# A change to a kernel

A Trainium2 kernel in raw Bass. Each change is traced through the code before it is run; then its result is given, and at the end why.

## The inputs

From the reference program:

~~~python
kernel_name = 'mk_xattn_ffn_d2_seqx_r4_43a457'
~~~

The reference program's inputs, by name, type and shape:

~~~text
x: float32 [16, 256, 256]
ctx_1024: float32 [16, 256, 256]
L0_xattn_igate_w: float32 [8, 768]
L0_xattn_igate_b: float32 [8]
L0_xattn_fgate_w: float32 [8, 768]
L0_xattn_fgate_b: float32 [8]
L0_xattn_ln_scale: float32 [256]
L0_ffn_gate_w: float32 [16, 256]
L0_ffn_Wg: float32 [16, 512, 256]
L0_ffn_Wu: float32 [16, 512, 256]
L0_ffn_Wd: float32 [16, 256, 512]
L0_ffn_Ws_g: float32 [512, 256]
L0_ffn_Ws_u: float32 [512, 256]
L0_ffn_Ws_d: float32 [256, 512]
L1_ffn_Wg: float32 [256, 8]
L1_ffn_bg: float32 [8]
L1_ffn_W1: float32 [8, 256, 1024]
L1_ffn_b1: float32 [8, 1024]
L1_ffn_W2: float32 [8, 1024, 256]
L1_ffn_b2: float32 [8, 256]
L1_ffn_gamma: float32 [256]
L1_ffn_beta: float32 [256]
~~~

## The kernel

This version passes the check below. Parts that the changes do not touch are left out, as marked.

~~~python
import numpy as np
import concourse.bass as bass
from concourse import mybir
from contextlib import ExitStack
FP = mybir.dt.float32
BF = mybir.dt.bfloat16
U32 = mybir.dt.uint32
I32 = mybir.dt.int32
FR = mybir.dt.float32r
ALU = mybir.AluOpType
ACT = mybir.ActivationFunctionType
AX = mybir.AxisListType
B, S, D, NH = 16, 256, 256, 8
N = B * S
E0, F0, CAP = 16, 512, 32
E1, H1 = 8, 1024
NT = N // 128
TS = 256
TILES = (2 * N + E1 * (TS - 1)) // TS
# ... lines 20 to 26 stand in the diff
    def up(self, *key, by=1):
        self.n += by
        self.at[key] = self.n
        return self.sem, by
    def of(self, *key):
        if not self.end:
            return self.sem, 1
        return self.sem, self.at[key]
    def all(self):
        return self.sem, self.end or 1
class Bank:
    def __init__(self, t):
        self.t, self.until = t, None
    def take(self, sig, *key):
        was, self.until = self.until, (sig, key)
        return was[0].of(*was[1]) if was else None
class Turns:
    def __init__(self, banks):
        self.banks, self.i, self.got = banks, -1, {}
    def take(self, use, sig, *key):
# ... lines 47 to 49 left out
        return bank.t, bank.take(sig, *key)
    def of(self, *use):
        return self.got.get(use, self.banks[0].t)
# ... lines 53 to 59 left out
def build(nc, A, out):
    ctx = ExitStack()
    with ctx:
        sigs = []
        def sig(name):
            s = Sig(ctx.enter_context(nc.semaphore(name)))
            sigs.append(s)
            return s
        def ring(name, n):
            return [sig(f"{name}{i}") for i in range(n)]
# ... lines 70 to 72 left out
        dH = dram("dH", [N, D])
        dACC = dram("dACC", [N, D])
        dZ = dram("dZ", [N + TS, D])
        dSL = dram("dSL", [SLROWS, 16])
        dOUT = dram("dOUT", [N + TS, D])
# ... lines 78 to 81 left out
        def in_turn(bs):
            turns.append(Turns(bs))
# ... lines 84 to 87 left out
            def sb(self, name, shape, dt=FP):
                return self.st.enter_context(nc.sbuf_tensor(name, shape, dt))
            def ring(self, name, n, shape, dt=FP):
                return [self.sb(f"{name}{i}", shape, dt) for i in range(n)]
        def rows(b):
            return slice(256 * b, 256 * b + 256)
        def by_chunk(t):
            return t.rearrange("(c p) d -> p c d", p=128)
        def to_all(a, n):
            return a.rearrange("(a n) -> a n", a=1).to_broadcast([128, n])
# ... lines 98 to 107 left out
        const_g = sig("const_pool")
# ... lines 109 to 116 left out
        pint = M1.sb("pint", [128, 2], I32)
# ... lines 118 to 155 left out
        gw_ld, small_ld, ws_ld, rw_ld = sig("gate_w_loaded"), sig("small_loaded"), sig("shared_w_loaded"), sig("router_w_loaded")
# ... lines 157 to 160 left out
        nM_st = sig("max_stored")
# ... lines 162 to 164 left out
        pe_prep, pe_att = sig("pe_prep"), sig("pe_attend")
        pe_tail, pe_ffn = sig("pe_tail"), sig("pe_shared")
        v_w, a_w = sig("dve_weights"), sig("act_weights")
        v_prep, v_att, v_tail = sig("dve_prep"), sig("dve_attend"), sig("dve_tail")
        v_ffn, v_rt = sig("dve_shared"), sig("dve_route")
        a_prep, a_att, a_tail = sig("act_prep"), sig("act_attend"), sig("act_tail")
        a_ffn, a_rt = sig("act_shared"), sig("act_route")
        g_prep, g_att, g_tail, g_ffn = sig("pool_prep"), sig("pool_attend"), sig("pool_tail"), sig("pool_shared")
# ... lines 173 to 184 left out
        def pe_stage1(pe):
# ... lines 186 to 196 left out
            def gates(g):
                bank, was = misc.take(("gate", g), v_prep, "rows", g)
# ... lines 199 to 280 left out
            def up(p, f, m):
                if p or f:
                    pe.wait_ge(*(a_ffn.of("gelu", *prev(p, f)) if m == 0 else v_ffn.of("gf", *prev(p, f))))
                if f == 0 and m == 0:
                    pe.wait_ge(*v_tail.of(2 * p + 1, "Hl"))
                    if p == 0:
                        pe.wait_ge(*v_w.of("ws", 2))
                n = 0
                for w, x in ((wsh, Hh), (wsh, Hl), (wsl, Hh)):
                    for k in range(2):
                        ins = pe.matmul(banks[4 + m].t[:, :], w[:, m, 512 * k + 128 * f:512 * k + 128 * f + 128],
                                        x[p % 2][:, k, :], start=n == 0, stop=n == 5)
                        n += 1
                ins.then_inc(*pe_ffn.up("up", p, f, m))
# ... lines 295 to 402 left out
        def dve_stage1(v):
# ... lines 404 to 416 left out
            def norm_q(b):
                s = qsm[b % 2]
                v.wait_ge(*g_prep.of("r", b))
                for c in range(2):
                    ins = v.tensor_scalar(xp[b % 4][:, c, :], xp[b % 4][:, c, :], s[:, c, 6:7], s[:, c, 8:9], ALU.subtract, ALU.mult)
                ins.then_inc(*v_prep.up("q", b))
            def forget_1(g):
                v.wait_ge(*pe_prep.of("gate", g))
                if g == 0:
                    v.wait_ge(*small_ld.all())
                bank = misc.of("gate", g)
                v.tensor_scalar(r_z[:, :], bank[:, 256:512], gb[:, 1:2], None, ALU.add).then_inc(*v_prep.up("z0", g))
                v.tensor_scalar(r_ig[:, :], bank[:, 0:256], gb[:, 0:1], None, ALU.add).then_inc(*v_prep.up("rows", g))
                v.wait_ge(*v_prep.of("z0", g))
                v.scalar_tensor_tensor(out=r_e[:, :], in0=r_z[:, :], scalar=-1.0, in1=r_z[:, :],
                                       op0=ALU.mult, op1=ALU.min).then_inc(*v_prep.up("e", g))
            def forget_2(g):
# ... lines 434 to 437 left out
                v.tensor_tensor_scan(r_cs[:, :], ones[:, 0:256], r_z[:, :], 0.0, ALU.mult, ALU.add).then_inc(*v_prep.up("cs", g))
# ... lines 439 to 443 left out
                v.tensor_scalar(r_nM[:, :], r_M[:, :], -1.0, None, ALU.mult).then_inc(*v_prep.up("nM", g))
                v.tensor_tensor(r_t[:, :], r_cs[:, :], r_M[:, :], ALU.add).then_inc(*v_prep.up("t", g))
            def weigh_scores(b, c):
# ... lines 447 to 449 left out
                for k in range(2):
                    s0 = 256 * c + 128 * k
                    d = Dm[b % 2][:, c, 4 * k:4 * k + 4, :]
                    v.tensor_tensor(d, quad[:, :, s0:s0 + 128], d, ALU.mult).then_inc(*v_att.up("C", b, c, k))
            def mask_state(b):
                v.wait_ge(*pe_att.of("KV", b))
                v.tensor_tensor(KV[b % 2][:, :, :, :], quad[:, 2, 0:264].rearrange("p (k h d) -> p k h d", k=2, h=4),
                                hm4[:, :].unsqueeze(1).unsqueeze(3).to_broadcast([128, 2, 4, 33]), ALU.mult).then_inc(*v_att.up("KV", b))
            def add_state(b):
                v.wait_ge(*pe_att.of("qKV", b))
                o = Oo[b % 2][:, 1, :, :]
                v.tensor_tensor(o, quad[:, 3, 0:264].rearrange("p (h d) -> p h d", h=8),
                                cols[b // 4 % 2][:, 5, heads(b)].unsqueeze(2).to_broadcast([128, 8, 33]), ALU.mult).then_inc(*v_att.up("O", b))
# ... lines 463 to 465 left out
            def tail_heads(b):
# ... lines 467 to 469 left out
                v.scalar_tensor_tensor(out=n_[:, 0, :, :], in0=o[:, :, :, 32], scalar=-1.0, in1=o[:, :, :, 32],
                                       op0=ALU.mult, op1=ALU.max).then_inc(*v_tail.up(b, "abs"))
# ... lines 472 to 477 left out
                v.tensor_tensor(h1[b % 2][:, :, :].rearrange("p c (h d) -> p (c h) d", h=8),
                                o[:, :, :, :].rearrange("p c h d -> p (c h) d")[:, :, 0:32],
                                n_[:, 0, :, :].rearrange("p c h -> p (c h)").unsqueeze(2).to_broadcast([128, 16, 32]),
                                ALU.mult).then_inc(*v_tail.up(b, "h"))
# ... lines 482 to 492 left out
                for c in range(2):
                    ins = v.scalar_tensor_tensor(out=h1[b % 2][:, c, :], in0=h1[b % 2][:, c, :], scalar=s[:, 0, c, 6:7],
                                                 in1=lns[:, :], op0=ALU.subtract, op1=ALU.mult)
                ins.then_inc(*v_tail.up(b, "hw"))
            def tail_residual(b):
# ... lines 498 to 501 left out
                for c in range(2):
                    ins = v.scalar_tensor_tensor(out=x1[b % 6][:, c, :], in0=h1[b % 2][:, c, :], scalar=s[:, 0, c, 8:9],
                                                 in1=xr[b % 2][:, c, :], op0=ALU.mult, op1=ALU.add)
# ... lines 505 to 513 left out
            def tail_norm(b):
# ... lines 515 to 519 left out
                for c in range(2):
                    ins = v.tensor_scalar(Ht[b % 2][:, c, :], x1[b % 6][:, c, :], s[:, 1, c, 6:7], s[:, 1, c, 8:9], ALU.subtract, ALU.mult)
# ... lines 522 to 527 left out
            def gate_up(p, f):
# ... lines 529 to 532 left out
                v.tensor_tensor(gf[:, :], gs[f % 2][:, :], banks[5].t[:, :], ALU.mult).then_inc(*v_ffn.up("gf", p, f))
            def add_down(p, tt):
                sum_down(v, p, tt)
            def route_max(r):
# ... lines 537 to 542 left out
                v.tensor_tensor(l3, l3, sm1[:, :].unsqueeze(2).to_broadcast([128, 16, E0]), ALU.subtract).then_inc(*v_rt.up("sub", r))
            def route_prob(r):
# ... lines 545 to 550 left out
                v.tensor_tensor(l3, l3, sm1[:, :].unsqueeze(2).to_broadcast([128, 16, E0]), ALU.mult).then_inc(*v_rt.up("prob", r))
            def route_pick(r, rounds=range(4)):
# ... lines 553 to 558 left out
                v.tensor_scalar(bof[:, :], pint[:, 1:2], float(2048 * r), None, ALU.add)
# ... lines 560 to 583 left out
            def gate_weights():
                v.wait_ge(*gw_ld.all())
# ... lines 586 to 588 left out
            def other_weights():
                v.wait_ge(*rw_ld.all())
# ... lines 591 to 693 left out
        def act_stage1(a):
# ... lines 695 to 778 left out
            for s in STEPS1:
# ... lines 780 to 819 left out
                else:
# ... lines 821 to 832 left out
                    if s == -3:
                        for m in range(3):
                            a.wait_ge(*ws_ld.all())
# ... lines 836 to 848 left out
        def pool_stage1(g):
# ... lines 850 to 854 left out
            g.iota(pint[:, 0:1], [[0, 1]], base=0, channel_multiplier=1).then_inc(*const_g.up("pint"))
# ... lines 856 to 859 left out
            g.affine_select(out=ident[:, :], in_=ident[:, :], compare_op=ALU.not_equal, fill=1.0,
                            base=0, pattern=[[-1, 128]], channel_multiplier=1).then_inc(*const_g.up("id"))
            g.affine_select(out=hm4[:, :], in_=ones[:, 0:4], compare_op=ALU.is_ge, fill=0.0,
                            base=0, pattern=[[-32, 4]], channel_multiplier=1).then_inc(*const_g.up("hm0"))
            g.affine_select(out=tri[:, :], in_=ones[:, 0:128], compare_op=ALU.is_ge, fill=0.0,
                            base=0, pattern=[[1, 128]], channel_multiplier=-1).then_inc(*const_g.up("tri"))
            g.wait_ge(*const_g.of("hm0"))
            g.affine_select(out=hm4[:, :], in_=hm4[:, :], compare_op=ALU.is_ge, fill=0.0,
                            base=31, pattern=[[32, 4]], channel_multiplier=-1)
            g.affine_select(out=stri[:, :], in_=ones[:, 0:128], compare_op=ALU.is_gt, fill=0.0,
                            base=0, pattern=[[1, 128]], channel_multiplier=-1).then_inc(*const_g.up("stri"))
            def rsqrt(s, sig_, what, b):
                g.tensor_scalar(s[:, :, 9:10], s[:, :, 7:8], EPS, None, ALU.add).then_inc(*sig_.up(what + "+", b))
                g.wait_ge(*sig_.of(what + "+", b))
                g.tensor_tensor(s[:, :, 8:9], s[:, :, 9:10], mhalf[:, :].unsqueeze(1).to_broadcast([128, 2, 1]),
# ... lines 875 to 878 left out
            def weigh_v(b):
# ... lines 880 to 883 left out
                g.tensor_tensor(wV[b % 2][:, :, :], V[b % 2][:, 0, :, :],
                                cols[b // 4 % 2][:, 4, heads(b)].unsqueeze(2).to_broadcast([128, 8, 33]), ALU.mult).then_inc(*g_att.up("wV", b))
            def causal(b, c):
# ... lines 887 to 889 left out
                g.affine_select(out=m, in_=m, compare_op=ALU.is_ge, fill=-1e30, base=0,
                                pattern=[[0, NH], [1, 128]], channel_multiplier=-1).then_inc(*g_att.up("M", b, c))
# ... lines 892 to 932 left out
        def sp_stage1(sp):
            def x_in(b):
                if b >= 4:
                    sp.wait_ge(*pe_prep.of("q", b - 4))
                sp.dma_start(xp[b % 4][:, :, :], by_chunk(A["x"][rows(b), :])).then_inc(*xp_ld[b % 4].up(b, by=16))
            def ctxT_in(b):
                if b >= 8:
                    sp.wait_ge(*pe_att.of("S", b - 8))
                sp.dma_start(cT[b % 8][:, :, :], A["ctxT"][:, rows(b)].rearrange("(k p) t -> p k t", p=128)
                             ).then_inc(*cT_ld[b % 8].up(b, by=16))
            def ctx_in(b):
                if b >= 2:
                    sp.wait_ge(*pe_att.of("KV", b - 2))
                sp.dma_start(cb[b % 2][:, :, :], by_chunk(A["ctx"][rows(b), :])).then_inc(*cb_ld[b % 2].up(b, by=16))
            def residual_in(b):
                if b >= 2:
                    sp.wait_ge(*v_tail.of(b - 2, "x1"))
                sp.dma_start(xr[b % 2][:, :, :], by_chunk(A["x"][rows(b), :])).then_inc(*xr_ld[b % 2].up(b, by=16))
# ... lines 951 to 961 left out
            def h_out(b):
                sp.wait_ge(*v_tail.of(b, "Ht"))
                sp.dma_start(by_chunk(dH[rows(b), :]), Ht[b % 2][:, :, :]).then_inc(*H_st[b % 2].up(b, by=16))
# ... lines 965 to 1017 left out
            for s in (*acc_st, *H_st):
                sp.wait_ge(*s.all())
        M1.st.close()
        M3 = Mem()
        W1 = M3.sb("W1", [128, E1, 2, H1])
        M2 = Mem()
        wraw = [M2.ring(f"wraw{m}", (2, 2, 1)[m], [128, 1024]) for m in range(3)]
        ewh = [M2.ring(f"ewh{m}", 2, [128, 1024], FR) for m in range(3)]
        ewl = [M2.ring(f"ewl{m}", 2, [128, 1024], FR) for m in range(3)]
        xe = M2.ring("xe", 2, [128, 4, D])
        xeh = M2.ring("xeh", 2, [128, 2, 512], FR)
        xel = M2.ring("xel", 2, [128, 2, 512], FR)
        eg = M2.ring("eg", 2, [128, 512])
        egf = M2.ring("egf", 2, [128, 512])
# ... lines 1032 to 1037 stand in the diff
        w1_ld = sig("w1_loaded")
        pe_ex, v_ex, a_ex = sig("pe_expert"), sig("dve_expert"), sig("act_expert")
        tb_ex = in_turn(banks[4:6])
        yb_ex = in_turn(banks[6:8])
        g0_ld = ring("first_x_gathered", 4)
        BPS = ((0,), (1,), (2, 3), ())
# ... lines 1044 to 1052 left out
            def up(x, f, m):
                bank = banks[2 * m + f % 2]
                was = bank.take(*((a_ex, "gelu", x, f) if m == 0 else (v_ex, "gf", x, f)))
                if was:
                    pe.wait_ge(*was)
                if f == 0:
                    pe.wait_ge(*v_ex.of("w", x, m))
                if f == 0 and m == 0:
                    pe.wait_ge(*v_ex.of("xl", x, 3))
                n = 0
                for a_, b_ in ((ewh, xeh), (ewl, xeh), (ewh, xel)):
                    for k in range(2):
                        ins = pe.matmul(bank.t[:, :], a_[m][x % 2][:, 512 * k + 128 * f:512 * k + 128 * f + 128],
                                        b_[x % 2][:, k, :], start=n == 0, stop=n == 5)
                        n += 1
                ins.then_inc(*pe_ex.up("up", x, f, m))
# ... lines 1069 to 1094 left out
        def dve_stage2(v):
# ... lines 1096 to 1104 left out
            def gate_up(x, f):
                v.wait_ge(*a_ex.of("gelu", x, f))
                v.wait_ge(*pe_ex.of("up", x, f, 1))
                v.tensor_tensor(egf[f % 2][:, :], eg[f % 2][:, :], banks[2 + f % 2].t[:, :], ALU.mult).then_inc(*v_ex.up("gf", x, f))
# ... lines 1109 to 1117 left out
            for x in range(E0):
                for f in range(4):
                    gate_up(x, f)
                    h_low(x, f)
                    if x + 1 < E0:
                        for bp in BPS[f]:
                            x_low(x + 1, bp)
                        if f < 2:
# ... lines 1126 to 1131 stand in the diff
                a.wait_ge(*ew_ld[m][x % len(wraw[m])].of(x))
                if x >= 2:
                    a.wait_ge(*pe_ex.of(*(("up", x - 2, 3, m) if m < 2 else ("dn", x - 2, 3))))
                a.copy(ewh[m][x % 2][:, :], raw[:, :]).then_inc(*a_ex.up("w", x, m))
            def x_high(x, bp):
                a.wait_ge(*pe_ex.of("x", x, bp))
# ... lines 1138 to 1175 left out
        def pool_stage2(g):
# ... lines 1177 to 1188 left out
                                     in_=ye[x % 2][:, tt, :], in_offset=None, compute_op=ALU.add).then_inc(*sc_st[tt].up(x, by=16))
            g.wait_ge(*v_rt.of("idx", 1))
            for s in H_st:
                g.wait_ge(*s.all())
            gather(0)
            gather(1)
# ... lines 1195 to 1200 stand in the diff
        def expert_w_in(sp, x, m):
            ring_ = len(wraw[m])
            if x >= ring_:
                sp.wait_ge(*v_ex.of("w", x - ring_, m))
            sp.dma_start(wraw[m][x % ring_][:, :].rearrange("p (k f) -> p k f", k=4 if m == 2 else 2),
                         A[("Wg", "Wu", "Wd")[m]][x].rearrange("(k p) f -> p k f", p=128)
                         ).then_inc(*ew_ld[m][x % ring_].up(x, by=16))
        def sp_stage2(sp):
            def w_load(x, m):
                expert_w_in(sp, x, m)
            w_load(1, 2)
            for x in range(E0):
# ... lines 1213 to 1218 stand in the diff
                    w_load(x + 2, 2)
        M2.st.close()
        FULL, PARTS = 2 * N // TS, E1 - 1
        VISITS = FULL + PARTS
# ... lines 1223 to 1230 stand in the diff
        gam = M6.sb("gam", [128, D])
        bet = M6.sb("bet", [128, D])
        M4 = Mem()
        before = M4.sb("before", [128, NT + 1, 8])
        rt3 = M4.ring("rt3", 2, [128, 5, 4, 8])
        c3T = M4.ring("c3T", 2, [128, 2, 512])
        mask3 = M4.sb("mask3", [128, 3, 128])
# ... lines 1238 to 1245 stand in the diff
        ti = M4.sb("ti", [128, FULL], I32)
        t256 = M4.sb("t256", [128, FULL])
        S3 = M4.ring("S3", 4, [128, 3, 128])
        x2 = M4.ring("x2", 4, [128, 4, D])
        z3 = M4.ring("z3", 3, [128, 4, D])
        Q3 = M4.ring("Q3", 2, [128, 4, D])
        zT = M4.ring("zT", 2, [128, 2, 512])
        xsm = M4.ring("xsm", 2, [128, 4, 16])
        zsm = M4.ring("zsm", 2, [128, 4, 16])
        en = M4.ring("en", 3, [128, 4, 2, 16])
        lg3 = M4.ring("lg3", 2, [128, 4, 8])
        v8 = M4.sb("v8", [128, 4, 8])
        i8 = M4.sb("i8", [128, 4, 8], U32)
        po = M4.ring("po", 3, [128, 4, 2], U32)
        cn = M4.sb("cn", [128, 6, 8])
        lo, hi, ov, key, own, val = (Q3[n // 4][:, n % 4, :].rearrange("p (t x) -> p t x", x=8) for n in range(6))
        code = M4.sb("code", [128, VISITS])
        codi = M4.sb("codi", [128, VISITS], I32)
# ... lines 1264 to 1270 stand in the diff
        z_st = ring("z_stored", 3)
        sx_st = ring("slots_written", 3)
        pe_l1, v_l1, a_l1, g_l1 = sig("pe_linear"), sig("dve_linear"), sig("act_linear"), sig("pool_linear")
        v_r3, c3_g = sig("dve_top2"), sig("pool_tables")
        sb3, qb3, tb3 = in_turn(banks[0:2]), in_turn(banks[2:4]), in_turn(banks[4:6])
        PAIRS = B // 2
        STEPS = range(PAIRS + 3)
        def at(j):
            return j if 0 <= j < PAIRS else None
# ... lines 1280 to 1283 left out
        def pe_stage3(pe):
# ... lines 1285 to 1317 left out
            def logits(j):
# ... lines 1319 to 1321 left out
                if j == 0:
                    pe.wait_ge(*r3_ld.all())
# ... lines 1324 to 1328 left out
            def places(j):
                was = banks[7].take(v_r3, j, "place")
                if was:
                    pe.wait_ge(*was)
                pe.wait_ge(*v_r3.of(j, "sums3"))
                pe.matmul(banks[7].t[:, 0:32], stri[:, :], rt3[j % 2][:, 3, :, :], start=True, stop=False)
                pe.matmul(banks[7].t[:, 0:32], ones[:, 0:128], before[:, 4 * j:4 * j + 4, :], start=False, stop=True).then_inc(*pe_l1.up("r", j))
# ... lines 1336 to 1346 stand in the diff
                if at(i + 1) is not None:
                    own_scores(2 * i + 2)
                    own_scores(2 * i + 3)
                if at(i - 2) is not None:
                    logits(i - 2)
            was = banks[6].take(v_r3, "cnt")
            pe.wait_ge(*was)
# ... lines 1354 to 1370 stand in the diff
                    v.wait_ge(*pe_l1.of("Q", b - 4))
                v.tensor_tensor(S3[b % 4][:, :, :], sb3.of(b)[:, 0:384].rearrange("p (m s) -> p m s", m=3),
                                mask3[:, :, :], ALU.mult).then_inc(*v_l1.up("S", b))
            def stats(s, t, to, j):
                for c in range(4):
# ... lines 1376 to 1383 left out
            def shift(s, to, j):
# ... lines 1385 to 1387 left out
                v.scalar_tensor_tensor(out=s[:, :, 10:11], in0=s[:, :, 6:7], scalar=-1.0, in1=s[:, :, 8:9],
                                       op0=ALU.mult, op1=ALU.mult).then_inc(*v_l1.up(to + "b", j))
# ... lines 1390 to 1405 left out
            def add_bias(j):
                v.wait_ge(*pe_l1.of("l", j))
                v.tensor_tensor(lg3[j % 2][:, :, :], banks[6].t[:, 0:32].rearrange("p (c x) -> p c x", c=4),
                                bgr[:, :].unsqueeze(1).to_broadcast([128, 4, 8]), ALU.add).then_inc(*v_l1.up("l", j))
# ... lines 1410 to 1412 left out
            def pick(p):
# ... lines 1414 to 1427 left out
                for k in range(2):
                    ins = v.tensor_tensor(oh[:, k, :, :], i8f[:, :, k:k + 1].to_broadcast([128, 4, 8]),
                                          io8f[:, :].unsqueeze(1).to_broadcast([128, 4, 8]), ALU.is_equal)
# ... lines 1431 to 1437 left out
            def slots(p):
                i8f, oh, prd, slot = fields(p)
                v.wait_ge(*a_l1.of("he", p))
                v.tensor_scalar(i8f[:, :, 4:5], i8f[:, :, 3:4], 1.0, None, ALU.add).then_inc(*v_r3.up(p, "1+"))
                v.wait_ge(*pe_l1.of("r", p))
                v.scalar_tensor_tensor(out=slot, in0=io8f[:, :].unsqueeze(1).to_broadcast([128, 4, 8]), scalar=float(REG),
                                       in1=banks[7].t[:, 0:32].rearrange("p (c x) -> p c x", c=4),
                                       op0=ALU.mult, op1=ALU.add).then_inc(*v_r3.up(p, "place"))
                if p >= 3:
                    v.wait_ge(*sx_st[p % 3].of(p - 3))
                v.tensor_copy(en[p % 3][:, :, :, 1].bitcast(I32), tok[:, 4 * p:4 * p + 4].unsqueeze(2).to_broadcast([128, 4, 2]))
                v.wait_ge(*v_r3.of(p, "1+"))
                v.reciprocal(en[p % 3][:, :, 0, 0:1], i8f[:, :, 4:5]).then_inc(*v_r3.up(p, "w0"))
                v.wait_ge(*v_r3.of(p, "place"))
                v.tensor_tensor(oh[:, :, :, :], oh[:, :, :, :], slot.unsqueeze(1).to_broadcast([128, 2, 4, 8]),
                                ALU.mult).then_inc(*v_r3.up(p, "ohp"))
                v.wait_ge(*v_r3.of(p, "w0"))
                v.tensor_tensor(en[p % 3][:, :, 1, 0:1], i8f[:, :, 3:4], en[p % 3][:, :, 0, 0:1], ALU.mult)
                v.wait_ge(*v_r3.of(p, "ohp"))
                for k in range(2):
                    ins = v.tensor_reduce(i8f[:, :, 6 + k], oh[:, k, :, :], AX.X, ALU.add)
                ins.then_inc(*v_r3.up(p, "sum"))
                v.wait_ge(*v_r3.of(p, "sum"))
                v.tensor_copy(po[p % 3][:, :, :], i8f[:, :, 6:8]).then_inc(*v_r3.up(p, "po"))
            mask_scores(0)
            mask_scores(1)
# ... lines 1464 to 1480 stand in the diff
                    mask_scores(2 * i + 2)
                    mask_scores(2 * i + 3)
                if at(i - 2) is not None:
                    if i == 2:
                        v.wait_ge(*r3_ld.all())
# ... lines 1486 to 1488 left out
            v.tensor_copy(cn[:, 2, :], banks[6].t[:, 0:8]).then_inc(*v_r3.up("cnt"))
            v.wait_ge(*v_r3.of("cnt"))
            def per_row(t):
                return t[:, :].unsqueeze(2).to_broadcast([128, FULL, 8])
            def per_expert(k):
                return cn[:, k, :].unsqueeze(1).to_broadcast([128, FULL, 8])
            v.tensor_tensor_scan(cn[:, 1, :], ones[:, 0:8], cn[:, 2, :], 0.0, ALU.mult, ALU.add).then_inc(*v_r3.up("ends"))
            v.wait_ge(*v_r3.of("ends"))
            v.tensor_tensor(cn[:, 3, :], cn[:, 1, :], cn[:, 2, :], ALU.subtract).then_inc(*v_r3.up("bases"))
            v.scalar_tensor_tensor(out=hi[:, :, :], in0=per_row(t256), scalar=float(TS), in1=per_expert(1), op0=ALU.add, op1=ALU.min).then_inc(*v_r3.up("hi"))
            v.wait_ge(*v_r3.of("bases"))
            v.tensor_tensor(lo[:, :, :], per_row(t256), per_expert(3), ALU.max).then_inc(*v_r3.up("lo"))
            v.tensor_tensor(val[:, :, :], per_row(t256), per_expert(3), ALU.subtract).then_inc(*v_r3.up("from"))
# ... lines 1502 to 1505 left out
            v.scalar_tensor_tensor(out=key[:, :, :], in0=ov[:, :, :], scalar=8.0, in1=per_expert(4), op0=ALU.mult, op1=ALU.add).then_inc(*v_r3.up("key"))
# ... lines 1507 to 1514 left out
            v.tensor_tensor(hi[:, :, :], own[:, :, :], lo[:, :, :], ALU.mult).then_inc(*v_r3.up("own rows"))
            v.wait_ge(*v_r3.of("own rows"))
            v.tensor_reduce(code[:, 0:FULL], hi[:, :, :], AX.X, ALU.add).then_inc(*v_r3.up("full code"))
            def decode(cols, what):
# ... lines 1519 to 1522 left out
                v.tensor_scalar(te[:, 1, cols], codi[:, cols], 65535, None, ALU.bitwise_and).then_inc(*v_r3.up(what + " tiles"))
            decode(slice(0, FULL), "full")
            v.tensor_scalar(key[:, :, :], val[:, :, :], float(TS // 2), 0.0, ALU.add, ALU.min).then_inc(*v_r3.up("back"))
# ... lines 1526 to 1530 left out
            v.tensor_tensor_scan(lo[:, :, :].rearrange("p t x -> p (t x)"), ones[:, :], flat, 0.0, ALU.mult, ALU.add).then_inc(*v_r3.up("rank"))
            v.wait_ge(*v_r3.of("begin"))
            v.scalar_tensor_tensor(out=val[:, :, :], in0=val[:, :, :], scalar=-float(E1 * REG), in1=per_expert(5),
                                   op0=ALU.add, op1=ALU.add).then_inc(*v_r3.up("part row"))
            v.wait_ge(*v_r3.of("part row"))
            v.tensor_tensor(val[:, :, :], val[:, :, :], own[:, :, :], ALU.mult).then_inc(*v_r3.up("part rows"))
            v.wait_ge(*v_r3.of("part rows"))
            v.wait_ge(*v_r3.of("rank"))
            for j in range(PARTS):
                ins = v.scalar_tensor_tensor(out=picked[j // 4][:, j % 4, :], in0=lo[:, :, :].rearrange("p t x -> p (t x)"), scalar=float(j + 1),
                                             in1=val[:, :, :].rearrange("p t x -> p (t x)"), op0=ALU.is_equal, op1=ALU.mult)
            ins.then_inc(*v_r3.up("picked"))
            v.wait_ge(*v_r3.of("picked"))
            v.tensor_reduce(code[:, FULL:FULL + 4], picked[0][:, :, :], AX.X, ALU.add)
            v.tensor_reduce(code[:, FULL + 4:VISITS], picked[1][:, 0:PARTS - 4, :], AX.X, ALU.add).then_inc(*v_r3.up("summed"))
            v.wait_ge(*v_r3.of("summed"))
            v.tensor_scalar(code[:, FULL:VISITS], code[:, FULL:VISITS], float(E1 * REG), None, ALU.add).then_inc(*v_r3.up("part code"))
            decode(slice(FULL, VISITS), "part")
        def act_stage3(a):
            a.dma_start(w1r[:, :, :], A["L1g"].rearrange("(k p) e -> p k e", p=128)).then_inc(*r3_ld.up("w", by=16))
# ... lines 1551 to 1560 stand in the diff
                    ins = a.activation(dst[:, c, :], src[:, c, :], ACT.Identity, scale=s[:, c, 8:9], bias=s[:, c, 10:11])
                ins.then_inc(*a_l1.up(key, j))
            def z_copy(b):
                j, t0 = b // 2, 256 * (b % 2)
                a.wait_ge(*pe_l1.of("T", b))
                if j >= 2 and b % 2 == 0:
# ... lines 1567 to 1584 left out
            for i in STEPS:
                if at(i - 2) is not None:
                    z_copy(2 * i - 4)
                    z_copy(2 * i - 3)
                if at(i + 1) is not None:
                    queries(i + 1)
                if at(i - 1) is not None:
                    j = i - 1
                    if j >= 3:
                        a.wait_ge(*z_st[j % 3].of(j - 3))
                    normed(z3[j % 3], x2[j % 4], zsm[j % 2], "z", "z", j)
                if at(i - 2) is not None:
# ... lines 1597 to 1604 stand in the diff
            g.iota(tok[:, :], [[128, NT]], base=0, channel_multiplier=1)
            g.iota(ti[:, :], [[1, FULL]], base=0, channel_multiplier=0).then_inc(*c3_g.up("iota"))
            def rsqrt(s, to, j):
                g.wait_ge(*v_l1.of(to + "v", j))
                g.tensor_tensor(s[:, :, 8:9], s[:, :, 9:10], mhalf[:, :].unsqueeze(1).to_broadcast([128, 4, 1]), ALU.pow).then_inc(*g_l1.up(to, j))
# ... lines 1610 to 1615 stand in the diff
                    g.indirect_dma_start(out=dSL[:, :], out_offset=bass.IndirectOffsetOnAxis(ap=po[p % 3][:, c, k:k + 1], axis=0),
# ... lines 1617 to 1634 stand in the diff
                    sp.wait_ge(*pe_l1.of("S", 2 * j - 3))
                sp.dma_start(c3T[j % 2][:, :, :], A["ctxT"][:, pair_rows(j)].rearrange("(k p) t -> p k t", p=128)).then_inc(*ct_ld[j % 2].up(j, by=16))
            def x_in(j):
                if j >= 4:
# ... lines 1639 to 1645 stand in the diff
            ctxT_in(1)
            for s in sc_st:
                sp.wait_ge(*s.all())
            for j in range(4):
                x_in(j)
            for i in STEPS:
                if at(i - 1) is not None:
                    j = i - 1
                    sp.wait_ge(*v_l1.of("x3", 2 * j + 1))
                    sp.dma_start(by_chunk(out[pair_rows(j), :]), x2[j % 4][:, :, :]).then_inc(*x3_st[j % 4].up(j, by=16))
                if at(i + 2) is not None:
                    ctxT_in(i + 2)
                if at(i - 1) is not None:
                    sp.wait_ge(*a_l1.of("z", j))
                    for d_ in (dZ, dOUT):
                        sp.dma_start(by_chunk(d_[pair_rows(j), :]), z3[j % 3][:, :, :]).then_inc(*z_st[j % 3].up(j, by=16))
                if i >= 1 and at(i + 3) is not None:
                    x_in(i + 3)
                for x in W2_AT.get(i, ()):
                    sp.dma_start(W2[:, x, :, :], A["W2"][x].rearrange("(k p) f -> p k f", p=128)).then_inc(*w2_ld.up(x, by=16))
            for s in (*x3_st, *z_st):
                sp.wait_ge(*s.all())
        M4.st.close()
# ... lines 1669 to 1675 left out
        xh = M7.ring("xh", 2, [128, 2, TS], FR)
        xl = M7.ring("xl", 2, [128, 2, TS], FR)
        gl = M7.ring("gl", 3, [128, 2, TS])
        hh = M7.ring("hh", 2, [128, 4, TS], FR)
        hl = M7.ring("hl", 2, [128, 4, TS], FR)
# ... lines 1681 to 1686 left out
        sy_st = sig("tile_y_added")
        pe_t, v_t, a_t = sig("pe_tile"), sig("dve_tile"), sig("act_tile")
        ab4 = in_turn(banks[1:4])
        UNITS = []
        for i in range(VISITS):
            UNITS.append((i, 1, 0))
            if i:
                UNITS.append((i - 1, 2, 1))
            UNITS += [(i, 1, 1), (i, 2, 0)]
        UNITS.append((VISITS - 1, 2, 1))
# ... lines 1697 to 1699 left out
        def width(i):
            return TS if ORDER[i] < FULL else TS // 2
        def blocks(i):
            return range(width(i) // 128)
        def pe_stage4(pe):
# ... lines 1705 to 1714 left out
            def up(i, half):
                n = UNIT[i, 1, half]
                vh, vl = (t[n % 3][:, :].rearrange("p (k f) -> p k f", k=2) for t in (wh, wl))
                for q_ in range(2):
                    bank, was = ab4.take((i, half, q_), a_t, "gelu", i, half, q_)
                    if was:
                        pe.wait_ge(*was)
                    if q_ == 0:
                        pe.wait_ge(*v_t.of("w", n))
                        if half == 0:
                            pe.wait_ge(*v_t.of("xl", i))
                    for c in range(2):
                        fs = slice(128 * (2 * q_ + c), 128 * (2 * q_ + c) + 128)
                        m = 0
                        for ww, xx in ((vh, xh), (vh, xl), (vl, xh)):
                            for k in range(2):
                                ins = pe.matmul(bank[:, TS * c:TS * c + width(i)], ww[:, k, fs], xx[i % 2][:, k, 0:width(i)], start=m == 0, stop=m == 5)
                                m += 1
                    ins.then_inc(*pe_t.up("up", i, half, q_))
# ... lines 1734 to 1769 left out
        def dve_stage4(v):
            regs = {}
            def expert(i):
                if i not in regs:
                    regs[i] = v.value_load(te[0:1, 0, ORDER[i]:ORDER[i] + 1], min_val=0, max_val=E1 - 1)
# ... lines 1775 to 1795 left out
            for n, (i, kind, half) in enumerate(UNITS):
# ... lines 1797 to 1806 left out
                elif half == 1:
# ... lines 1808 to 1815 left out
                    v.tensor_scalar(y1[i % 2][:, tt, :], y1[i % 2][:, tt, :], es[i % 6][:, tt, 0:1], None, ALU.mult).then_inc(*v_t.up("yw", i))
        def act_stage4(a):
            regs = {}
            def expert(i):
                if i not in regs:
                    regs[i] = a.value_load(te[0:1, 0, ORDER[i]:ORDER[i] + 1], min_val=0, max_val=E1 - 1)
                    regs.pop(i - 2, None)
                return regs[i]
            def w_high(n):
                i, kind, half = UNITS[n]
                if (kind, half) != (2, 1):
                    if n == 2:
                        a.wait_ge(*w2_ld.all())
# ... lines 1829 to 1836 left out
            for s in (w1_ld, *x3_st, *z_st):
                a.wait_ge(*s.all())
# ... lines 1839 to 1842 left out
            for n, (i, kind, half) in enumerate(UNITS):
                if n + 2 < len(UNITS):
                    w_high(n + 2)
                if kind == 1:
                    for q_ in range(2):
# ... lines 1848 to 1855 left out
                        for c in range(2):
                            cc = 4 * half + 2 * q_ + c
                            ins = a.activation(g_[:, c, 0:width(i)], ab4.of(i, half, q_)[:, TS * c:TS * c + width(i)], ACT.Gelu, bias=b1c[i % 6][:, cc:cc + 1])
# ... lines 1859 to 1865 left out
                elif half == 1 and width(i) == TS:
                    a.wait_ge(*v_t.of("y", i, 0))
                    a.activation(y1[i % 2][:, 0, :], y1[i % 2][:, 0, :], ACT.Copy, scale=es[i % 6][:, 0, 0:1]).then_inc(*a_t.up("yw", i))
        def pool_stage4(g):
# ... lines 1870 to 1879 left out
            for i in range(VISITS):
                if i + 3 < VISITS:
                    gather(i + 3)
                if i == 4:
                    g.wait_ge(*ln_ld.all())
                if 0 <= i - 4 < B:
                    g.dma_start(by_chunk(out[rows(i - 4), :]), bet[:, :].unsqueeze(1).to_broadcast([128, 2, D]), accum_op=ALU.add
# ... lines 1887 to 1893 left out
            g.wait_ge(*sy_st.all())
            g.wait_ge(*beta_st.all())
        def sp_stage4(sp):
            def entries(i):
                if i >= 6:
                    sp.wait_ge(*sy_st.of(i - 6))
                r = sp.value_load(te[0:1, 1, ORDER[i]:ORDER[i] + 1], min_val=0, max_val=E1 * REG)
                sp.dma_start(es[i % 6][:, 0:len(blocks(i)), :], dSL[bass.ds(r, width(i)), 0:2].rearrange("(c p) d -> p c d", p=128)).then_inc(*es_ld[i % 6].up(i, by=16))
            def biases(i):
                r = sp.value_load(te[0:1, 0, ORDER[i]:ORDER[i] + 1], min_val=0, max_val=E1 - 1)
# ... lines 1904 to 1908 left out
                sp.dma_start(b2c[i % 4][:, :], A["b2"][bass.ds(r, 1), :].to_broadcast([128, D])).then_inc(*b2_ld[i % 4].up(i, by=16))
            for s in sx_st:
                sp.wait_ge(*s.all())
# ... lines 1912 to 1922 left out
        fsm = M8.ring("fsm", PAIRS, [128, 4, 16])
        zc = M8.ring("zc", PAIRS, [128, 4, D])
        nc_ = M8.ring("nc", 4, [128, 4, D])
        xc = M8.ring("xc", 3, [128, 4, D])
        ADDED = 2 * (PAIRS - 3)
        fz_ld, fx_ld = ring("moe_loaded", B), ring("x3_loaded", 3)
        out_ad, out_st = ring("out_added", 8), sig("out_stored")
        v_f, a_f, g_f = sig("dve_final"), sig("act_final"), sig("pool_final")
        def dve_stage5(v):
# ... lines 1932 to 1944 left out
            def shift(j):
                s = fsm[j]
                v.wait_ge(*g_f.of("r", j))
                v.scalar_tensor_tensor(out=s[:, :, 10:11], in0=s[:, :, 6:7], scalar=-1.0, in1=s[:, :, 8:9],
                                       op0=ALU.mult, op1=ALU.mult).then_inc(*v_f.up("b", j))
            def scale(b):
                n = nc_[b // 2 % 4][:, chunks(b), :]
                v.wait_ge(*a_f.of("n", b))
                v.tensor_tensor(n, n, gam[:, :].unsqueeze(1).to_broadcast([128, 2, D]), ALU.mult).then_inc(*v_f.up("g", b))
                if b >= ADDED:
                    v.wait_ge(*v_f.of("g", b))
                    v.wait_ge(*fx_ld[(b - ADDED) // 2].all())
                    v.tensor_tensor(n, n, xc[(b - ADDED) // 2][:, chunks(b), :], ALU.add).then_inc(*v_f.up("y", b))
            for j in range(PAIRS + 1):
                if j < PAIRS:
                    stats(j)
                if j == 1:
                    v.wait_ge(*ln_ld.all())
                if j:
                    scale(2 * j - 2)
                if j < PAIRS:
# ... lines 1966 to 1968 left out
        def act_stage5(a):
            for j in range(PAIRS):
# ... lines 1971 to 1979 left out
        def pool_stage5(g):
            def add(b):
                g.wait_ge(*v_f.of("g", b))
                g.dma_start(by_chunk(out[rows(b), :]), nc_[b // 2 % 4][:, chunks(b), :], accum_op=ALU.add
                            ).then_inc(*out_ad[b % 8].up(b, by=16))
            for j in range(PAIRS):
                s = fsm[j]
                g.wait_ge(*v_f.of("v", j))
                g.tensor_tensor(s[:, :, 8:9], s[:, :, 9:10], mhalf[:, :].unsqueeze(1).to_broadcast([128, 4, 1]), ALU.pow).then_inc(*g_f.up("r", j))
# ... lines 1989 to 1991 left out
        def sp_stage5(sp):
            sp.wait_ge(*sy_st.all())
            for b in range(B):
                sp.dma_start(zc[b // 2][:, chunks(b), :], by_chunk(dOUT[rows(b), :])).then_inc(*fz_ld[b].up(by=16))
            sp.wait_ge(*beta_st.all())
            for b in range(ADDED, B):
                sp.dma_start(xc[(b - ADDED) // 2][:, chunks(b), :], by_chunk(out[rows(b), :])).then_inc(*fx_ld[(b - ADDED) // 2].up(b, by=16))
            for b in range(ADDED, B):
                sp.wait_ge(*v_f.of("y", b))
                sp.dma_start(by_chunk(out[rows(b), :]), nc_[b // 2 % 4][:, chunks(b), :]).then_inc(*out_st.up(b, by=16))
            for s in (*out_ad, out_st):
                sp.wait_ge(*s.all())
# ... lines 2004 to 2035 left out
def kernel(**inputs):
# ... lines 2037 to 2040 left out
    arrays = {
        "x": i["x"].reshape(N, D),
        "ctx": i["ctx_1024"].reshape(N, D),
        "ctxT": t(i["ctx_1024"].reshape(N, D)),
# ... lines 2045 to 2053 left out
        "W1": i["L1_ffn_W1"], "b1": t(i["L1_ffn_b1"].reshape(E1, 8, 128)),
# ... lines 2055 to 2063 left out
    out = nc.dram_tensor("out_0", [N, D], FP, kind="ExternalOutput").ap()
# ... lines 2065 to 2067 left out
~~~

## The check

Each version is built for the chip and then run in the instruction-level simulator with its race detector on. The run must end, and the outputs must be finite and agree with the reference within bounds. A version can fail by a data race, a semaphore race, a deadlock, NaN or inf, wrong values, a read of memory that it has not written, or a refusal by the build. The simulator fills memory that was never written with NaN and refuses most reads of bytes that still belong to an earlier tile.

## Change 1, to the kernel above

~~~diff
--- before.py
+++ after.py
@@ -20,7 +20,7 @@
 EPS = 1e-5
 REG = N + TS
 R32 = float(np.sqrt(32.0))
-SLROWS = (E1 * REG + TS + 2047) // 2048 * 2048
+SLROWS = (E1 * REG + TS + 1023) // 1024 * 1024
 class Sig:
     def __init__(self, sem):
         self.sem, self.n, self.end, self.at = sem, 0, 0, {}
@@ -1032,6 +1032,8 @@
         ehh = M2.ring("ehh", 2, [128, 4, 512], FR)
         ehl = M2.ring("ehl", 2, [128, 4, 512], FR)
         ye = M2.ring("ye", 2, [128, 4, D])
+        sli = M2.sb("sli", [128, 8], I32)
+        slz = M2.sb("slz", [128, 8, 16])
         ew_ld = [ring(f"expert_w{m}_loaded", (2, 2, 1)[m]) for m in range(3)]
         ga_ld = ring("expert_x_gathered", 2)
         sc_st = ring("expert_y_added", 4)
@@ -1126,6 +1128,11 @@
                             w_low(x + 1, f)
                 if x + 1 < E0:
                     w_low(x + 1, 2)
+                if x == 3:
+                    v.wait_ge(*sl_g.of("rows"))
+                    v.tensor_scalar(sli[:, :], sli[:, :], TS - 1, None, ALU.bitwise_and).then_inc(*v_sl.up("in tile"))
+                    v.wait_ge(*v_sl.of("in tile"))
+                    v.tensor_scalar(slz[:, :, 1:2].bitcast(I32), sli[:, :].unsqueeze(2), N, None, ALU.add).then_inc(*v_sl.up("empty"))
         def act_stage2(a):
             def w_high(x, m):
                 raw = wraw[m][x % len(wraw[m])]
@@ -1195,6 +1202,9 @@
             for x in range(E0 + 1):
                 if x + 2 < E0:
                     gather(x + 2)
+                if x == 1:
+                    g.memset(slz[:, :, :], 0.0)
+                    g.iota(sli[:, :], [[1, 8]], base=0, channel_multiplier=8).then_inc(*sl_g.up("rows"))
                 if x:
                     for tt in range(4):
                         scatter(x - 1, tt)
@@ -1213,6 +1223,11 @@
                 for f in range(2):
                     if x + 2 < E0:
                         w_load(x + 2, f)
+                if x == 5:
+                    sp.wait_ge(*v_sl.of("empty"))
+                    sp.dma_start(dSL.rearrange("(k p j) e -> p k (j e)", p=128, j=8),
+                                 slz[:, :, :].rearrange("p j e -> p (j e)").unsqueeze(1).to_broadcast([128, SLROWS // 1024, 128])
+                                 ).then_inc(*init_st.up("slots", by=16))
                 if x % 2 == 0:
                     sp.dma_start(W1[:, x // 2, :, :], A["W1"][x // 2].rearrange("(k p) f -> p k f", p=128)).then_inc(*w1_ld.up(x, by=16))
                 if x + 2 < E0:
@@ -1223,8 +1238,8 @@
         ORDER = []
         for t in range(FULL):
             ORDER.append(t)
-            if t % 4 == 3 and t // 4 < PARTS:
-                ORDER.append(FULL + t // 4)
+            if t % 4 == 3 and t > 3:
+                ORDER.append(FULL + t // 4 - 1)
         M6 = Mem()
         W2 = M6.sb("W2", [128, E1, 8, D])
         te = M6.sb("te", [128, 2, VISITS], I32)
@@ -1238,8 +1253,6 @@
         w1r = M4.sb("w1r", [128, 2, E1])
         bgr = M4.sb("bgr", [128, E1])
         zer = M4.sb("zer", [128, 2, D])
-        sli = M4.sb("sli", [128, 16], I32)
-        slz = M4.sb("slz", [128, 16, 16])
         io8 = M4.sb("io8", [128, 8], I32)
         io8f = M4.sb("io8f", [128, 8])
         tok = M4.sb("tok", [128, NT], I32)
@@ -1264,7 +1277,8 @@
         top = M4.sb("top", [128, FULL])
         picked = [zT[n][:, :, :].rearrange("p k (j t) -> p (k j) t", j=2) for n in range(2)]
         ln_ld, beta_st = sig("final_w_loaded"), sig("beta_added")
-        r3_ld, w2_ld, init_st = sig("top2_w_loaded"), sig("w2_loaded"), sig("slots_cleared")
+        r3_ld, w2_ld, init_st, pad_st = sig("top2_w_loaded"), sig("w2_loaded"), sig("slots_cleared"), sig("pads_cleared")
+        sl_g, v_sl = sig("pool_empty_slots"), sig("dve_empty_slots")
         ct_ld = ring("ctxT_loaded", 2)
         x2_ld = ring("x2_loaded", 4)
         x3_st = ring("x3_stored", 4)
@@ -1336,11 +1350,11 @@
             own_scores(0)
             own_scores(1)
             for i in STEPS:
+                if at(i - 3) is not None:
+                    places(i - 3)
                 if at(i - 1) is not None:
                     attend(2 * i - 2)
                     attend(2 * i - 1)
-                if at(i - 3) is not None:
-                    places(i - 3)
                 if at(i - 2) is not None:
                     z_transposed(2 * i - 4)
                     z_transposed(2 * i - 3)
@@ -1354,17 +1368,9 @@
             pe.matmul(banks[6].t[:, 0:8], ones[:, 0:128], before[:, NT, :], start=True, stop=True).then_inc(*pe_l1.up("n"))
         def dve_stage3(v):
             for m, t in ((0, tri), (1, ones), (2, tri)):
-                v.tensor_copy(mask3[:, m, :], t[:, 0:128])
-            v.wait_ge(*c3_g.of("iota"))
-            v.tensor_scalar(sli[:, :], sli[:, :], TS - 1, None, ALU.bitwise_and).then_inc(*v_r3.up("sli"))
-            v.wait_ge(*v_r3.of("sli"))
-            v.tensor_scalar(slz[:, :, 1:2].bitcast(I32), sli[:, :].unsqueeze(2), N, None, ALU.add).then_inc(*v_r3.up("slz"))
-            v.tensor_copy(io8f[:, :], io8[:, :])
-            v.tensor_scalar(t256[:, :], ti[:, :], float(TS), None, ALU.mult).then_inc(*v_r3.up("tables"))
-            v.wait_ge(*v_r3.of("tables"))
-            v.tensor_scalar(cn[:, 4, :], io8f[:, :], -1.0, 7.0, ALU.mult, ALU.add)
-            v.tensor_scalar(cn[:, 5, :], io8f[:, :], 65536.0 + REG, None, ALU.mult).then_inc(*v_r3.up("codes"))
-            v.wait_ge(*v_r3.of("codes"))
+                ins = v.tensor_copy(mask3[:, m, :], t[:, 0:128])
+            ins.then_inc(*v_r3.up("masks"))
+            v.wait_ge(*v_r3.of("masks"))
             def mask_scores(b):
                 v.wait_ge(*pe_l1.of("S", b))
                 if b >= 4:
@@ -1464,17 +1470,24 @@
             x_stats(0)
             v.memset(before[:, 0, :], 0.0)
             shift(xsm[0], "x", 0)
+            v.wait_ge(*c3_g.of("iota"))
+            v.tensor_copy(io8f[:, :], io8[:, :])
+            v.tensor_scalar(t256[:, :], ti[:, :], float(TS), None, ALU.mult).then_inc(*v_r3.up("tables"))
+            v.wait_ge(*v_r3.of("tables"))
+            v.tensor_scalar(cn[:, 4, :], io8f[:, :], -1.0, 7.0, ALU.mult, ALU.add)
+            v.tensor_scalar(cn[:, 5, :], io8f[:, :], 65536.0 + REG, None, ALU.mult).then_inc(*v_r3.up("codes"))
+            v.wait_ge(*v_r3.of("codes"))
             for i in STEPS:
                 if at(i + 1) is not None:
                     x_stats(i + 1)
+                if at(i - 3) is not None:
+                    slots(i - 3)
                 if at(i - 1) is not None:
                     add_attention(2 * i - 2)
                     add_attention(2 * i - 1)
                     z_stats(i - 1)
                 if at(i + 1) is not None:
                     shift(xsm[(i + 1) % 2], "x", i + 1)
-                if at(i - 3) is not None:
-                    slots(i - 3)
                 if at(i - 1) is not None:
                     shift(zsm[(i - 1) % 2], "z", i - 1)
                 if at(i + 1) is not None:
@@ -1551,10 +1564,7 @@
             a.dma_start(bgr[:, :], to_all(A["bg"], E1)).then_inc(*r3_ld.up("b", by=16))
             a.wait_ge(*c3_g.of("zer"))
             for d_ in (dOUT, dZ):
-                a.dma_start(by_chunk(d_[N:N + TS, :]), zer[:, :, :]).then_inc(*init_st.up("zer", by=16))
-            a.wait_ge(*v_r3.of("slz"))
-            a.dma_start(dSL.rearrange("(k p j) e -> p k (j e)", p=128, j=16),
-                        slz[:, :, :].rearrange("p j e -> p (j e)").unsqueeze(1).to_broadcast([128, SLROWS // 2048, 256])).then_inc(*init_st.up("slots", by=16))
+                a.dma_start(by_chunk(d_[N:N + TS, :]), zer[:, :, :]).then_inc(*pad_st.up("zer", by=16))
             def normed(dst, src, s, to, key, j):
                 a.wait_ge(*v_l1.of(to + "b", j))
                 for c in range(4):
@@ -1597,8 +1607,6 @@
                     gap_exp(i - 2)
         def pool_stage3(g):
             g.memset(zer[:, :, :], 0.0).then_inc(*c3_g.up("zer"))
-            g.memset(slz[:, :, :], 0.0)
-            g.iota(sli[:, :], [[1, 16]], base=0, channel_multiplier=16)
             for t in en:
                 g.memset(t[:, :, :, :], 0.0)
             g.iota(io8[:, :], [[1, 8]], base=0, channel_multiplier=0)
@@ -1610,6 +1618,7 @@
             def slots_out(p, c):
                 if p == 0 and c == 0:
                     g.wait_ge(*init_st.all())
+                    g.wait_ge(*pad_st.all())
                 if c == 0:
                     g.wait_ge(*v_r3.of(p, "po"))
                 for k in range(2):
@@ -1617,18 +1626,16 @@
                                          in_=en[p % 3][:, c, k, :], in_offset=None).then_inc(*sx_st[p % 3].up(p, by=16))
             rsqrt(xsm[0], "x", 0)
             for i in STEPS:
-                if at(i - 4) is not None:
-                    slots_out(i - 4, 3)
                 if at(i + 1) is not None:
                     rsqrt(xsm[(i + 1) % 2], "x", i + 1)
+                if at(i - 3) is not None:
+                    slots_out(i - 3, 0)
+                    slots_out(i - 3, 1)
                 if at(i - 1) is not None:
                     rsqrt(zsm[(i - 1) % 2], "z", i - 1)
                 if at(i - 3) is not None:
-                    for c in range(3):
-                        slots_out(i - 3, c)
-            slots_out(PAIRS - 1, 3)
-            for s in sx_st:
-                g.wait_ge(*s.all())
+                    slots_out(i - 3, 2)
+                    slots_out(i - 3, 3)
         def sp_stage3(sp):
             def ctxT_in(j):
                 if j >= 2:
@@ -1639,7 +1646,7 @@
                     sp.wait_ge(*x3_st[j % 4].of(j - 4))
                     sp.wait_ge(*a_l1.of("z", j - 4))
                 sp.dma_start(x2[j % 4][:, :, :], by_chunk(dACC[pair_rows(j), :])).then_inc(*x2_ld[j % 4].up(j, by=16))
-            W2_AT = {0: (0, 1, 2), 1: (3, 4), 2: (5, 6), 3: (7,)}
+            W2_AT = {x: (x,) for x in range(E1)}
             sp.wait_ge(*pe_ex.of("x", E0 - 1, 3))
             sp.wait_ge(*pe_ex.of("up", E0 - 2, 3, 1))
             ctxT_in(0)
~~~

### Trace

1. Hunks in order.
 - `SLROWS` is rounded to 1024 instead of 2048.
 - `sli` [128,8] and `slz` [128,8,16] move from M4 to the end of M2.
 - DVE stage 2 at x == 3 masks `sli` and writes `slz` column 1 (`sl_g`, `v_sl`).
 - Pool stage 2 at x == 1 does the memset and iota.
 - SP stage 2 at x == 5 stores `slz` to `dSL` (`init_st`).
 - `ORDER` shifts the partial tiles by four.
 - The M4 copies of `sli` and `slz` go.
 - `pad_st`, `sl_g` and `v_sl` are new.
 - PE `places` moves to the front of the step.
 - The DVE tables move after `shift(xsm[0])`, with `"masks"` as a new key.
 - DVE `slots` moves before `add_attention`.
 - The ACT pad stores go to `pad_st`, and the ACT `dSL` store goes.
 - Pool `slots_out` is regrouped and its final `sx_st` wait goes.
 - `W2_AT` is one expert per step.

2. Sizes. REG = 4096 + 256 = 4352, and 8·4352 + 256 = 35072. Rounded to 1024 this is 35840 = 35·1024. By its declared bounds the largest read starts at 34816 and covers 256 rows, ending at 35072, in range. The store views `dSL` as p=128, j=8, so [128, 35, 128]; the source is 8·16 = 128 wide, broadcast to 35. Row 1024k + 8p + j receives N + ((8p+j) & 255), which equals N + (row mod 256). The same table as before results.

3. Space in M2, in bytes: wraw 20480, ewh 24576, ewl 24576, xe 8192, xeh 8192, xel 8192, eg 4096, egf 4096, ehh 16384, ehl 16384, ye 8192, together 143360. The new tiles add 32 + 512, giving 143904. W1 is 65536, so 209440. The Trainium skill gives about 208 KiB usable, leaving about 3,400 for the persistent tiles. Seen uses suggest `ones` at 1024 and `ident`, `tri`, `stri` at 512 each, 2560, plus indices and weights. The declarations are left out, so the total cannot be completed; about 800 bytes remain for them. This stays a residual risk.

4. Names and fill of `slz`. `init_st`, `sl_g` and `v_sl` are made below the stage functions that use them. The driver lines are left out, but stage functions are closures and the tiles of later stages are made between them, so they resolve at call time if called at the end. Pool: `g.memset(slz...)` and then `g.iota(sli...)` with `sl_g` "rows". Each core runs its own share in order, so iota completion on all cores covers the memset. DVE waits "rows", masks, increments "in tile", waits for it, writes `slz[:, :, 1:2]` and increments "empty"; SP waits "empty". Every byte is written before the store.

5. Can that chain block? Pool reaches x == 1 after gather(3), whose buffer is freed by expert 1's transposes, early on PE. DVE waits after expert 3. SP at x == 5 has already waited for weights consumed in DVE iteration 4, beyond the new DVE block. No cycle forms.

6. Does writing `slz` hit stage 1 tiles? Its offset past the persistent tiles is 208928, in the last few KiB. By gather(3) the PE, and through weights and x parts DVE and ACT, are in stage 2, and Pool waited for `H_st`. The M1 layout is left out; nothing printed puts a live stage 1 tile there.

7. Does stage 3 overwrite `slz` while the store still reads it? Only Pool waits `init_st`. M6: 65536 + 312 + 2048 = 67896. M4 now: before 1056, rt3 1280, c3T 8192, mask3 1536, w1r and bgr 96, zer 2048, io8 and io8f 64, tok, ti and t256 384, S3 6144, x2 16384, z3 12288, Q3 8192, zT 8192, the two sm rings 1024, en 1536, the rest about 1240. That is 69656, ending at 137552. `slz` starts near 143392, beyond it. For stage 4, `slots(3)` on DVE waits `sx_st[0].of(0)`, which follows Pool's `init_st` wait, and later ACT and PE work follows DVE. The lifetime closes.

8. M4 tiles after `zer` move down 1088 bytes. `en` is now at 134776..136312, crossing the tail of `ehl[1]` (up to 135168) and `ye[0]`. Pool memsets it after issuing scatter(15, 3), which needs `ye` of expert 15, hence PE's last down matmul, so the `ehl[1]` reads are over. `ye[0]` belongs to expert 14; its scatter waits are partly left out, but accumulating DMAs onto shared rows need serialising by semaphore, and old `en` lay in `ye[0]` too. `io8`, `tok` and `ti` fall in `xeh[1]`, long consumed. x2, z3, Q3, zT and xsm are reached only through loads behind SP's `sc_st` waits.

9. DVE prologue. `mask3` is guarded by "masks" on the third copy, and DVE is FIFO. `io8f`, `t256`, `cn[:, 4]` and `cn[:, 5]` first serve `pick` at i = 2 and the epilogue; they are written after the "iota" wait. Pool issues "iota" before `rsqrt(xsm[0])`, which DVE's `shift` needs, so there is no cycle. The removed "slz" waiter on ACT goes with its key.

10. Steps by hand. At i = 3: PE `places(0)` needs "sums3" of 0, produced by DVE in step 2. DVE does x_stats(4), then `slots(0)`, needing "he" of 0 from ACT step 2 and "r" of 0, now PE's first work. Pool does rsqrt x(4), `slots_out(0, 0..1)` after "po", rsqrt z(2), then chunks 2 and 3. At i = 6, `slots(3)` waits `sx_st[0]` of 0, all issued in Pool step 3. At i = 10, `slots(7)` waits for 4, issued in step 7, and chunk 3 of 7 is issued in the same step, replacing the removed tail. DVE's `shift` x needs Pool's first item. Bank 7 is taken after "place" of j-1. Nothing circles.

11. `init_st.all()` is 16 and `pad_st.all()` is 32; Pool waits both before the first indirect write, which orders the `dSL` clear. The dZ and dOUT pad writes are covered by the same queue.

12. The removed `sx_st` wait on Pool: SP stage 4 still runs `for s in sx_st: sp.wait_ge(*s.all())` before reading `dSL`, and gathers take indices from `es`. Could a stage 4 tile overwrite `en` or `po` while the last indirect DMA reads them? They sit about 66 KiB into M7's range; the visible late tiles (`hh`, `hl`, `y1`) are written only after a gather. The first M7 tiles are left out, lying lower.

13. `ORDER`: t = 7, 11, ..., 31 gives FULL + 0..6, seven parts, 39 entries. Visit 38 is now a partial of width 128; `blocks`, `width` and the ACT `width(i) == TS` test handle it by index. `W2_AT` loads experts 0..7 at i = 0..7, all within STEPS of 11; `w2_ld.all()` follows.

14. Weighing: no fault was followed to an end. The riskiest new access is the SP store of `slz` outliving M2, closed by the layout in step 7 and `g.wait_ge(*init_st.all())`. The remaining doubts are the tight stage 2 space and unseen stage 4 lines. The forecast is a pass.

Verdict before the run: it passes the check (chance of passing: 77 in 100).

### Result

The version passed the check. It also gave the right result on a Trainium2 chip.

## Why change 1 passed

A near version failed with a data race:

~~~text
RaceCondition: Single-core race (core 0)
READ(mask3) without proper synchronization with prior op WRITE(mask3) which is DVE instruction #934, but this READ is only synchronized with DVE instructions through #933.
Prior Instruction I-10859 : DVE TensorCopy out=[dt.float32@mask3_set:[[384, 128], [1, 128]]] in=[dt.float32@tri_set:[[128, 128], [1, 128]]] 
Current Instruction I-10863 : DVE TensorTensor wait:S[pe_linear]>=1 out=[dt.float32@S30_set:[[384, 128], [1, 384]]] in=[dt.float32@quad_set:[[2048, 128], [1, 384]], dt.float32@mask3_set:[[384, 128], [1, 384]]] op=AluOpType.mult  update:S[dve_linear]++1
~~~

From that version to this one:

~~~diff
--- before.py
+++ after.py
@@ -1369,5 +1369,7 @@
         def dve_stage3(v):
             for m, t in ((0, tri), (1, ones), (2, tri)):
-                v.tensor_copy(mask3[:, m, :], t[:, 0:128])
+                ins = v.tensor_copy(mask3[:, m, :], t[:, 0:128])
+            ins.then_inc(*v_r3.up("masks"))
+            v.wait_ge(*v_r3.of("masks"))
             def mask_scores(b):
                 v.wait_ge(*pe_l1.of("S", b))
~~~

The easiest break was the DVE prologue of stage 3. The old code followed the three `mask3` copies with the `sli`/`slz` and table operations, and with waits on "sli", "tables" and "codes" among and after them. Those waits stood between the last copy and the first `mask_scores`, and each increment came from a later DVE instruction, so they covered the copies. The change moves the `sli`/`slz` operations to stage 2 and the "tables" and "codes" part below `mask_scores(0)`. With the block gone, only `v.wait_ge(*pe_l1.of("S", b))` precedes the read of `mask3[:, :, :]`, and that is a PE signal.

The near version shows the gap: its message names the DVE TensorCopy into `mask3_set` as instruction #934 and the TensorTensor reading `mask3_set`, synchronized only through #933, with its wait on `pe_linear`. This version adds `ins.then_inc(*v_r3.up("masks"))` on the third copy and `v.wait_ge(*v_r3.of("masks"))`.

The rule is in the message and in the Vector engine page: DVE issue order and DRAIN do not make a same-engine read-after-write safe; a semaphore does. Whether the near version reads stale values on a chip was not run.

The other risk, `slz` dying with M2 while SP's store reads it, is held by `g.wait_ge(*init_st.all())` before the first slot write, with later tiles placed below `slz` in stage 3.

The trace in hindsight. The forecast was right. Step 9 met the deciding place and named the guard, "`mask3` is guarded by "masks" on the third copy", but did not note that the removed waits had done this work; its "DVE is FIFO" serves only to let the third copy's increment stand for the first two.

Step 11 is false in "The dZ and dOUT pad writes are covered by the same queue": the covering line is `g.wait_ge(*pad_st.all())`, which that step itself cites for 32, and the DMA page gives no completion order by queue.

Steps 3, 6, 8 and 12 rested partly on left-out declarations or waits. The pass settles that the build found space and that the simulator saw no race over those tiles.

To carry over. When a block of same-engine operations with semaphore waits is moved or removed, check which earlier writes those waits also covered, and that a wait or an explicit drain on that engine still covers them before the first read.
